# A change to a kernel

A Trainium2 kernel in raw Bass. Each change is traced through the code before it is run; then its result is given, and at the end why.

## The inputs

From the reference program:

~~~python
kernel_name = 'mk_seq_postln_d2_jaxref_r4_7f2bab'
~~~

The reference program's inputs, by name, type and shape:

~~~text
L0_attn_x: float32 [4, 1024, 256]
L0_attn_w_qkv: float32 [768, 256]
L0_attn_w_out: float32 [256, 256]
L0_ffn_W_r: float32 [256, 256]
L0_ffn_W_k: float32 [256, 256]
L0_ffn_W_v: float32 [256, 256]
L0_ffn_mu_r: float32 [256]
L0_ffn_mu_k: float32 [256]
L1_attn_Wq: float32 [256, 256]
L1_attn_bq: float32 [256]
L1_attn_Wk: float32 [256, 256]
L1_attn_bk: float32 [256]
L1_attn_Wv: float32 [256, 256]
L1_attn_bv: float32 [256]
L1_attn_Wo: float32 [256, 256]
L1_attn_bo: float32 [256]
L1_attn_random_features: float32 [16, 64]
L1_ffn_ln1_g: float32 [256]
L1_ffn_ln1_b: float32 [256]
L1_ffn_Wqkv: float32 [256, 768]
L1_ffn_Wproj: float32 [256, 256]
L1_ffn_ln2_g: float32 [256]
L1_ffn_ln2_b: float32 [256]
L1_ffn_Wgate: float32 [256, 8]
L1_ffn_W1: float32 [8, 256, 1024]
L1_ffn_b1: float32 [8, 1024]
L1_ffn_W2: float32 [8, 1024, 256]
L1_ffn_b2: float32 [8, 256]
~~~

## The kernel

This version passes the check below. Parts that the changes do not touch are left out, as marked.

~~~python
from collections import namedtuple
from contextlib import ExitStack
import numpy as np
import concourse.bass as bass
from concourse import mybir
ALU = mybir.AluOpType
ACT = mybir.ActivationFunctionType
AX = mybir.AxisListType
F32 = mybir.dt.float32
BF16 = mybir.dt.bfloat16
U32 = mybir.dt.uint32
P = 128
B, T, D = 4, 1024, 256
NT = T // P
NC = D // P
H, HD = 16, 16
HG = 4
NG = H // HG
WINDOW = 64
HALF = HD // 2
SCALE = HD ** -0.5
SLOTS = 6
KS = SLOTS * HD
KM = KS + 3
WQ = P + WINDOW
E_, F_, TOPK = 8, 1024, 2
N = B * T
CAP = 2 * N // E_
NF = F_ // P
CT = CAP // P
# ... lines 31 to 36 stand in the diff
def semaphores(nc, ctx, prefix, names):
    made = {n: ctx.enter_context(nc.semaphore(f"{prefix}_{n}")) for n in names.split()}
    return named(dict(made, all=[h for n, h in made.items() if not n.endswith("_gathered")]))
def clear(nc, sems):
    with nc.Block() as block:
        @block.gpsimd
        def _(pool):
            for s in sems.all:
                pool.sem_clear(s)
def dve_chain(dve, sem):
    count = [0]
    def link(ins):
        count[0] += 1
# ... lines 50 to 55 stand in the diff
        def pieces(t, keys):
            if windowed:
                return [((2 * j, 2 * j + 1), 0, 0) for j in range(2)]
            first, last = (0, P * t + P) if keys else (P * t, T)
            cuts = [first] + [c for c in (BANK,) if first < c < last] + [last]
            return [((h,), a, e) for h in range(HG) for a, e in zip(cuts[:-1], cuts[1:])]
        def prep(g):
            out = []
            for k in range(5):
                cuts = [(x, g, k) for x in ("proj", "rot", "high", "rest", "mid", "low")] if k < 4 else []
                turns = [("turn", g, 2 * k - 2), ("turn", g, 2 * k - 1)] if k else []
                out += cuts[:3] + turns[:1] + cuts[3:5] + turns[1:] + cuts[5:]
            return out if g < NG else []
        def maxima(g):
            return [("max", g, t, x) for t in range(NT) for x in pieces(t, True)] + [("rows", g)] if g < NG else []
        def exps(g):
# ... lines 72 to 91 stand in the diff
        for x in steps:
            kind = {"rows": "turn", "rot": "cut", "high": "cut", "rest": "cut", "mid": "cut", "low": "cut"}.get(x[0], x[0])
            self.order[x] = count[kind] = count.get(kind, -1) + 1
            if kind in ("max", "exp", "out"):
                self.bank[x] = len(ring) % self.RING
                self.after[x] = ring[-self.RING] if len(ring) >= self.RING else None
                ring.append(x)
        self.last_exp = {x[1:3]: self.order[x] for x in steps if x[0] == "exp"}
        self.last_values = {x[1:3]: self.order[x] for x in steps if x[0] == "values"}
        self.first = {}
        for x in steps:
            self.first.setdefault((x[0],) + x[1:3] if x[0] == "exp" else x[:2], x)
    def wait_bank(self, eng, x, s):
        y = self.after[x]
        if y is not None:
            eng.wait_ge({"max": s.max_read, "exp": s.exp_done, "out": s.out_read}[y[0]], self.order[y] + 1)
def attention(nc, b, u, s, windowed, x_dram=None):
    plan = Script(windowed)
    order = plan.order
# ... lines 111 to 116 stand in the diff
            if x_dram is not None:
                for h in range(2):
                    sp.dma_start(u.src[:, 4 * h:4 * h + 4, :], x_dram[bass.ds(b, 1), BANK * h:BANK * (h + 1), :]
                                 .rearrange("o (t p) d -> p (o t) d", p=P)).then_inc(s.src_in, 16)
            for g in range(NG):
                sp.wait_ge(s.tr_read, order[("rows", g)] + 1)
                for j in range(3):
                    sp.dma_start(u.qk[g % 3][KS + j:KS + j + 1, 0:HG, :].rearrange("o h (t q) -> o (h t) q", q=P),
                                 u.mrow[32 * j:32 * j + 32, :]).then_inc(s.m_rows, 16)
            sp.wait_ge(s.m_rows, 48 * NG)
        @block.tensor
# ... lines 128 to 145 stand in the diff
                        out = u.pj[:, 0:384].rearrange("p (a t c) -> p a t c", a=3, t=2)[:, :, t, :]
                        for c in range(NC):
                            ins = pe.matmul(out, u.xt[:, c, P * (2 * k + t):P * (2 * k + t + 1)],
                                            w_sb[:, c, g, :].rearrange("p (a c) -> p a c", a=3),
                                            start=(c == 0), stop=(c == NC - 1))
                    ins.then_inc(s.pj_ready, 1)
                elif kind == "turn":
                    t = x[2]
                    if n:
                        pe.wait_ge(s.tr_read, n)
                    pe.wait_ge(s.cut, order[("low", g, t // 2)] + 1)
                    pe.wait_ge(s.repeated, 4 * g + t // 2 + 1)
                    st = u.stack[(t // 2) % 2]
                    for h in range(2 * HG):
                        ins = pe.transpose(u.tr[0:KS, h, :], st[:, h // HG, (t % 2) * HG + h % HG, :], u.id16[:, :])
                    ins.then_inc(s.tr_ready, 1)
                elif kind == "rows":
                    pe.wait_ge(s.tr_read, n)
                    pe.wait_ge(s.m_parts, g + 1)
# ... lines 165 to 172 stand in the diff
                        k0, w = max(0, P * t - WINDOW), min(WQ, P * t + P)
                        out = heads_in_bank(x, w)
                        pe.matmul(out, u.id16[:, :], u.mask_q[:, :, WQ - w:WQ], start=True, stop=True,
                                  skip_group_check=True)
                        for h in heads:
                            ins = pe.matmul(out[:, h % 2, :], q[0:KS, h, P * t:P * t + P], q[0:KS, HG + h, k0:k0 + w],
                                            start=False, stop=True, skip_group_check=True)
                    else:
                        h, last = heads[0], e == P * t + P
                        if last:
                            pe.matmul(r[:, P * t - a:P * t - a + P], u.id16[:, :], u.causal_q[:, :], start=True,
                                      stop=True, skip_group_check=True)
                        ins = pe.matmul(r[:, 0:e - a], q[0:KS, h, P * t:P * t + P], q[0:KS, HG + h, a:e],
                                        start=not last, stop=True, skip_group_check=True)
                    ins.then_inc(s.max_ready, 1)
                elif kind == "exp":
                    t, (heads, a, e) = x[2:]
                    if t == 0:
                        pe.wait_ge(s.m_rows, 48 * (g + 1))
                    plan.wait_bank(pe, x, s)
                    r = u.psum[:, plan.bank[x], :]
                    if windowed:
                        q0, w = P * t, min(WQ, T - P * t)
                        out = heads_in_bank(x, w)
                        pe.matmul(out, u.id16[:, :], u.mask_k[:, :, 0:w], start=True, stop=True,
                                  skip_group_check=True)
                        for h in heads:
                            ins = pe.matmul(out[:, h % 2, :], q[0:KM, HG + h, P * t:P * t + P], q[0:KM, h, q0:q0 + w],
                                            start=False, stop=True, skip_group_check=True)
                    else:
                        h, first = heads[0], a == P * t
                        if first:
                            pe.matmul(r[:, 0:P], u.id16[:, :], u.causal_k[:, :], start=True, stop=True,
                                      skip_group_check=True)
                        ins = pe.matmul(r[:, 0:e - a], q[0:KM, HG + h, P * t:P * t + P], q[0:KM, h, a:e],
                                        start=not first, stop=True, skip_group_check=True)
                    ins.then_inc(s.exp_ready, 1)
                elif kind == "values":
                    t, (a, e) = x[2:]
                    pe.wait_ge(s.exp_done, plan.last_exp[(g, t)] + 1)
                    if t == 0 and g:
                        pe.wait_ge(s.o_read, g)
                    first = a in (0, BANK) and (t == 0 or a > P * t) if windowed else t == 0
                    shift = P * t if windowed else 0
                    for h in range(HG):
                        ins = pe.matmul(u.ot[32 * h:32 * h + 32, a:e], u.v[g % 3][:, t, h, :],
                                        u.probs[t % 2][:, h, a - shift:e - shift], start=first, stop=True,
                                        tile_position=(0, 32 * h), skip_group_check=True)
                    ins.then_inc(s.pv_done, 1)
                elif kind == "out":
                    pe.wait_ge(s.o_read, g + 1)
                    plan.wait_bank(pe, x, s)
                    for t in range(4):
                        ins = pe.transpose(u.psum[:, plan.bank[x], P * t:P * t + P],
                                           u.ot_sb[:, BANK * x[2] + P * t:BANK * x[2] + P * t + P], u.id32[:, :])
# ... lines 228 to 236 stand in the diff
                    else:
                        act.activation(u.xt[:, c, BANK * h:BANK * h + BANK], u.psum[:, 2 * c + h, :], ACT.Identity,
                                       scale=u.ln1g[:, c:c + 1], bias=u.ln1b[:, c:c + 1]).then_inc(s.xt_read, 1)
            for x in plan.steps:
                kind, g = x[:2]
                n = order.get(x)
                if kind == "exp":
                    t, (heads, a, e) = x[2:]
                    act.wait_ge(s.exp_ready, n + 1)
                    if plan.first[x[:3]] == x and NT * g + t >= 2:
                        back = divmod(NT * g + t - 2, NT)
                        act.wait_ge(s.pv_done, plan.last_values[back] + 1)
                    if windowed:
                        w = min(WQ, T - P * t)
                        act.activation(u.probs[t % 2][:, heads[0]:heads[0] + 2, 0:w], heads_in_bank(x, w),
                                       ACT.Exp, scale=SCALE).then_inc(s.exp_done, 1)
# ... lines 253 to 258 stand in the diff
                    act.activation(u.qk[g % 3][0:KS, :, P * t:P * t + P], u.tr[0:KS, :, :], ACT.Copy
                                   ).then_inc(s.tr_read, 1)
                elif kind == "rows":
                    act.wait_ge(s.tr_ready, n + 1)
                    if g:
                        act.wait_ge(s.m_rows, 48 * g)
                    act.activation(u.mrow[0:KS, :], u.tr[0:KS, 0, :], ACT.Copy).then_inc(s.tr_read, 1)
                elif kind == "collect":
                    act.wait_ge(s.pv_done, plan.last_values[(g, NT - 1)] + 1)
                    if g:
                        act.wait_ge(s.out_ready, 2 * g)
                    act.activation(u.ot_sb[:, :], u.ot[:, :], ACT.Copy).then_inc(s.o_read, 1)
        @block.vector
        def _(dve):
            link = dve_chain(dve, s.chain)
            def rotate(x):
                _, g, k = x
                i = order[x]
                dve.wait_ge(s.pj_ready, i + 1)
                if i:
                    dve.wait_ge(s.cut, order[("rot", (i - 1) // 4, (i - 1) % 4)] + 1)
                src = u.pj[:, 0:256].rearrange("p (a y) -> p a y", a=2)
                table = (slice(None), slice(2 * k, 2 * k + 2), slice(None))
                cos = u.cos[table].rearrange("p t y -> p (t y)").unsqueeze(1).broadcast_to([P, 2, P])
                sin = u.sin[table].rearrange("p t (h d) -> p (t h) d", d=HD)
                dve.tensor_tensor(u.ra[:, :, :], src, cos, ALU.mult)
                halves = src.rearrange("p a (h d) -> p a h d", d=HD)
                for y in range(2):
                    dve.tensor_tensor(u.rb[:, :, :].rearrange("p a (h d) -> p a h d", d=HD)[:, :, :, HALF * y:HALF * y + HALF],
                                      halves[:, :, :, HALF * (1 - y):HALF * (1 - y) + HALF],
                                      sin[:, :, HALF * y:HALF * y + HALF].unsqueeze(1).broadcast_to([P, 2, 2 * HG, HALF]),
                                      ALU.mult)
                dve.tensor_copy(u.v[g % 3][:, 2 * k:2 * k + 2, :, 0:HD].rearrange("p t h d -> p (t h) d"),
                                u.pj[:, 256:384].rearrange("p (h d) -> p h d", d=HD)).then_inc(s.pj_read, 1)
            def cut(x):
                kind, g, k = x
                st = u.stack[k % 2][:, :, :, :].rearrange("p a x (s d) -> p (a x) s d", d=HD)
                rot = u.rot[:, :, :].rearrange("p a (h d) -> p (a h) d", d=HD)
                rest = u.rest[:, :, :].rearrange("p a (h d) -> p (a h) d", d=HD)
                half = 2 * HG
                if order[x]:
                    dve.wait_ge(s.cut, order[x])
                if kind == "rot":
                    dve.wait_ge(s.pj_read, order[("proj", g, k)] + 1)
                    ins = dve.tensor_tensor(u.rot[:, :, :], u.ra[:, :, :], u.rb[:, :, :], ALU.add)
                elif kind == "high":
                    i = 4 * g + k - 2
                    if i >= 0:
                        dve.wait_ge(s.tr_ready, order[("turn", i // 4, 2 * (i % 4) + 1)] + 1)
                    ins = dve.tensor_copy(st[:, :, 0, :], rot)
                elif kind == "rest":
                    ins = dve.tensor_tensor(rest, rot, st[:, :, 0, :], ALU.subtract)
                elif kind == "mid":
                    ins = dve.tensor_copy(st[:, :, 3, :], rest)
                else:
                    dve.tensor_tensor(st[:, 0:half, 5, :], rest[:, 0:half, :], st[:, 0:half, 3, :], ALU.subtract)
                    ins = dve.tensor_tensor(st[:, half:2 * half, 2, :], rest[:, half:2 * half, :],
                                            st[:, half:2 * half, 3, :], ALU.subtract)
                ins.then_inc(s.cut, 1)
            def parts_of_maxima(g):
                dve.wait_ge(s.max_read, max(order[y] for y in plan.steps if y[:2] == ("max", g)) + 1)
                m = u.mneg[:, :, :]
                if not windowed:
                    link(dve.tensor_tensor(m[:, :, 4:NT], m[:, :, 4:NT], u.mhalf[:, :, :], ALU.min))
                m = m.rearrange("p h t -> p (h t)")
                if g:
                    dve.wait_ge(s.tr_ready, order[("rows", g - 1)] + 1)
                link(dve.tensor_copy(u.mparts[:, 0:32], m))
                link(dve.tensor_tensor(u.mrest[:, :], m, u.mparts[:, 0:32], ALU.subtract))
                link(dve.tensor_copy(u.mparts[:, 32:64], u.mrest[:, :]))
                dve.tensor_tensor(u.mparts[:, 64:96], u.mrest[:, :], u.mparts[:, 32:64], ALU.subtract
                                  ).then_inc(s.m_parts, 1)
                dve.wait_ge(s.m_parts, g + 1)
            for x in plan.steps:
                kind, g = x[:2]
                n = order.get(x)
                if kind == "proj":
                    rotate(x)
                elif kind in ("rot", "high", "rest", "mid", "low"):
                    cut(x)
                elif kind == "max":
                    t, (heads, a, e) = x[2:]
                    dve.wait_ge(s.max_ready, n + 1)
                    if windowed:
                        ins = dve.tensor_reduce(u.mneg[:, heads[0]:heads[0] + 2, t], heads_in_bank(x, min(WQ, P * t + P)),
                                                AX.X, ALU.max, negate=True)
                    else:
                        h = heads[0]
                        out = u.mneg[:, h, t:t + 1] if e == P * t + P else u.mhalf[:, h, t - 4:t - 3]
                        ins = dve.tensor_reduce(out, u.psum[:, plan.bank[x], 0:e - a], AX.X, ALU.max, negate=True)
                    ins.then_inc(s.max_read, 1)
                elif kind == "rows":
                    parts_of_maxima(g)
                elif kind == "out":
                    y = x[2]
                    dve.wait_ge(s.out_ready, n + 1)
                    r = u.psum[:, plan.bank[x], :].rearrange("p (t h x) -> p t h x", t=4, h=HG)
                    if n:
                        dve.wait_ge(s.out_read, n)
                    link(dve.reciprocal(u.rden[:, :, :], r[:, :, :, HD]))
                    dve.tensor_tensor(
                        u.o[:, 4 * y:4 * y + 4, HG * HD * g:HG * HD * (g + 1)].rearrange("p t (h d) -> p t h d", h=HG),
                        r[:, :, :, 0:HD], u.rden[:, :, :].unsqueeze(3).broadcast_to([P, 4, HG, HD]),
# ... lines 362 to 376 stand in the diff
def constants():
    inv = 1.0 / 10000.0 ** (np.arange(0, HD, 2, dtype=np.float32) / HD)
    angle = (np.arange(T, dtype=np.float32)[:, None] * inv.astype(np.float32)).astype(np.float32)
    cos, sin = np.cos(angle), np.sin(angle)
    def by_tile(x):
        return np.tile(x.reshape(NT, P, HD).transpose(1, 0, 2), HG).astype(np.float32)
    p, w, f = np.arange(P)[:, None], np.arange(WQ)[None], np.arange(P)[None]
    behind = p + WINDOW - w
    mask_q = np.where((behind >= 0) & (behind < WINDOW), 0.0, NEG)
    ahead = w - p
    mask_k = np.where((ahead >= 0) & (ahead < WINDOW), 0.0, NEG)
    return {
        "c_cos": by_tile(np.concatenate([cos, cos], -1)),
        "c_sin": by_tile(np.concatenate([-sin, sin], -1)),
        "c_id32": np.eye(P, dtype=np.float32),
        "c_tables": np.concatenate(
            [np.eye(P), mask_q, mask_q, mask_k, mask_k, np.where(f <= p, 0.0, NEG), np.where(f >= p, 0.0, NEG),
             f >= p], 1).astype(np.float32),
        "c_blocks": (p // HD == f // HD).astype(np.float32),
        "c_iota": np.repeat(np.arange(E_, dtype=np.float32)[None], P, 0),
        "c_token": (P * np.arange(NT)[None] + p).astype(np.uint32),
    }
def sbuf(nc, ctx, made, name, shape, dtype=F32):
    made[name] = ctx.enter_context(nc.sbuf_tensor(f"b_{name}", shape, dtype))
def attention_buffers(nc, ctx, u):
    sbuf(nc, ctx, u, "cos", [P, NT, HG * HD])
    sbuf(nc, ctx, u, "sin", [P, NT, HG * HD])
    sbuf(nc, ctx, u, "id16", [P, P], BF16)
    sbuf(nc, ctx, u, "mask_q", [P, 2, WQ], BF16)
    sbuf(nc, ctx, u, "mask_k", [P, 2, WQ], BF16)
    sbuf(nc, ctx, u, "causal_q", [P, P], BF16)
    sbuf(nc, ctx, u, "causal_k", [P, P], BF16)
    sbuf(nc, ctx, u, "src", [P, NT, D])
    sbuf(nc, ctx, u, "xt", [P, NC, T])
    sbuf(nc, ctx, u, "o", [P, NT, D])
    for name in "ra rb rot rest".split():
        sbuf(nc, ctx, u, name, [P, 2, P])
    sbuf(nc, ctx, u, "mneg", [P, HG, NT])
    sbuf(nc, ctx, u, "mhalf", [P, HG, NT - 4])
    sbuf(nc, ctx, u, "mrest", [P, HG * NT])
    sbuf(nc, ctx, u, "mparts", [P, KS], BF16)
    sbuf(nc, ctx, u, "mrow", [P, P], BF16)
    sbuf(nc, ctx, u, "ot_sb", [P, T])
    sbuf(nc, ctx, u, "rden", [P, 4, HG])
    for name, shape, dtype, n in (("stack", [P, 2, 2 * HG, KS], BF16, 2), ("qk", [P, 2 * HG, T], BF16, 3),
                                  ("v", [P, NT, HG, 32], F32, 3), ("probs", [P, HG, T], F32, 2)):
        for i in range(n):
            sbuf(nc, ctx, u, f"{name}{i}", shape, dtype)
        u[name] = [u[f"{name}{i}"] for i in range(n)]
    psum = u["psum"]
    u["ot"] = psum[:, 4:6, :].rearrange("p a x -> p (a x)")
    u["pj"] = psum[:, 6, :]
    u["tr"] = psum[:, 7, :].bitcast(BF16).rearrange("p (h x) -> p h x", x=P)
def norm_variance(dve, link, y, u, s):
    for t in range(NT):
        ins = dve.bn_stats(u.bn[:, t, :], y[:, t, :])
    link(ins)
    for t in range(NT):
        ins = dve.bn_aggr(u.mv[:, t, :], u.bn[:, t, :])
    link(ins)
    dve.tensor_scalar(u.var[:, :], u.mv[:, :, 1], EPS, None, ALU.add).then_inc(s.var_ready, 1)
def norm_root(act, u, s, k):
    act.wait_ge(s.var_ready, k + 1)
    act.activation(u.lnv[:, :], u.var[:, :], ACT.Ln).then_inc(s.ln_done, 1)
    act.wait_ge(s.ln_done, k + 1)
    act.activation(u.root[:, :], u.lnv[:, :], ACT.Exp, scale=-0.5).then_inc(s.root_ready, 1)
def norm_apply(dve, link, y, out, u, s, k):
    dve.wait_ge(s.root_ready, k + 1)
    link(dve.tensor_tensor(u.nt[:, :], u.root[:, :], u.root[:, :], ALU.mult))
    link(dve.tensor_tensor(u.nt[:, :], u.nt[:, :], u.var[:, :], ALU.mult))
    link(dve.tensor_scalar(u.nt[:, :], u.nt[:, :], -0.5, 1.5, ALU.mult, ALU.add))
    link(dve.tensor_tensor(u.rstd[:, :], u.root[:, :], u.nt[:, :], ALU.mult))
    for t in range(NT):
        ins = dve.tensor_scalar(out[:, t, :], y[:, t, :], u.mv[:, t, 0:1], u.rstd[:, t:t + 1],
                                ALU.subtract, ALU.mult)
    return ins
NORM_SEMS = " var_ready ln_done root_ready chain "
def turn_tiles(pe, src, u, s):
    for c in range(NC):
        for h in range(2):
# ... lines 457 to 459 left out
def take_turned(act, dst, u, s, k, gain=None, offset=None):
    for c in range(NC):
        for h in range(2):
            act.wait_ge(s.turned, 4 * k + 2 * c + h + 1)
            d = dst[:, c, BANK * h:BANK * h + BANK]
            if gain is None:
                act.activation(d, u.psum[:, 2 * c + h, :], ACT.Copy).then_inc(s.taken, 1)
# ... lines 467 to 561 left out
def linear_attention(nc, u, s):
    with nc.Block() as block:
# ... lines 564 to 599 left out
        def _(act):
# ... lines 601 to 609 left out
            act.activation(u.mt[:, :, :].rearrange("p c x -> p (c x)"), u.psum[:, 5, 0:D], ACT.Copy).then_inc(s.m_done, 1)
            act.wait_ge(s.a_ready, 1)
            act.activation(u.am[:, :, :].rearrange("p c x -> p (c x)"), u.psum[:, 6, :], ACT.Copy).then_inc(s.a_done, 1)
# ... lines 613 to 615 left out
        def _(pool):
            pool.wait_ge(s.turned, 4)
            pool.tensor_tensor(u.src[:, :, :], u.src[:, :, :], u.bo[:, :].unsqueeze(1).broadcast_to([P, NT, D]),
                               ALU.add).then_inc(s.res_ready, 1)
        @block.vector
        def _(dve):
# ... lines 622 to 628 left out
            for k in range(4):
                dve.wait_ge(s.k_ready, k + 1)
                dve.tensor_tensor(u.kx[:, 2 * k:2 * k + 2, :], bank_pair(u, 4 + k % 2),
                                  u.bk[:, :].unsqueeze(1).broadcast_to([P, 2, D]), ALU.add).then_inc(s.k_add, 1)
# ... lines 633 to 635 left out
                dve.tensor_tensor(u.y[:, 2 * k:2 * k + 2, :], bank_pair(u, 6 + k % 2),
                                  u.bv[:, :].unsqueeze(1).broadcast_to([P, 2, D]), ALU.add).then_inc(s.v_done, 1)
# ... lines 638 to 645 left out
            dve.tensor_tensor(u.kvm[:, :, :], u.psum[:, 4, 0:D].rearrange("p (c x) -> p c x", c=NC),
                              u.blocks[:, :].unsqueeze(1).broadcast_to([P, NC, P]), ALU.mult).then_inc(s.kvm_done, 1)
# ... lines 648 to 660 left out
def route(nc, b, u, s, z_dram, x4_dram, slots_dram):
    with nc.Block() as block:
# ... lines 663 to 672 left out
        def _(pe):
# ... lines 674 to 688 left out
            for t in range(NT):
# ... lines 690 to 693 left out
                ins = pe.matmul(out, u.ones16[:, :], u.before[:, :], start=False, stop=True)
# ... lines 695 to 703 left out
        def _(dve):
# ... lines 705 to 717 left out
            dve.tensor_tensor(u.gexp[:, :, :], lg[:, :, :], top[:, :, 0:1].broadcast_to([P, NT, E_]), ALU.subtract
# ... lines 719 to 723 left out
            for k in range(TOPK):
                ins = dve.tensor_tensor(u.is_it[:, k, :, :], u.iota[:, :].unsqueeze(1).broadcast_to([P, NT, E_]),
                                        u.expert[:, k, :].unsqueeze(2).broadcast_to([P, NT, E_]), ALU.is_equal)
# ... lines 727 to 736 left out
            link(dve.tensor_tensor(u.gate[:, :, :], u.gate[:, :, :], u.gsum[:, :].unsqueeze(1).broadcast_to([P, TOPK, NT]),
# ... lines 738 to 753 left out
            link(dve.tensor_tensor(u.before[:, :], u.before[:, :], u.count[:, :], ALU.add))
# ... lines 755 to 773 left out
def experts(nc, i, u, s, z_dram, w1_dram, w2_dram, b2_dram, y_dram):
    with nc.Block() as block:
# ... lines 776 to 801 left out
        def _(pe):
            def turn(j):
# ... lines 804 to 812 left out
            for j in range(2):
                turn(j)
# ... lines 815 to 854 left out
        def _(dve):
# ... lines 856 to 858 left out
            for q in range(CT):
# ... lines 860 to 863 left out
                dve.tensor_tensor(u.ye[q % 2][:, :, :], u.psum[:, 4 + k, :].rearrange("p (t d) -> p t d", t=2),
                                  u.b2b[j][:, :].unsqueeze(1).broadcast_to([P, 2, D]), ALU.add).then_inc(s.y_done, 1)
    clear(nc, s)
COMBINE_SEMS = "sliced x4_in r0_gathered r1_gathered r2_gathered r3_gathered r4_gathered r5_gathered r6_gathered r7_gathered sum_done out_ready out_done" + NORM_SEMS
def combine(nc, b, u, s, x4_dram, y_dram, out_dram):
    gathered = (s.r0_gathered, s.r1_gathered, s.r2_gathered, s.r3_gathered, s.r4_gathered, s.r5_gathered,
                s.r6_gathered, s.r7_gathered)
    with nc.Block() as block:
        @block.gpsimd
        def _(pool):
            pool.wait_ge(s.sliced, 1)
            for t in range(NT):
                for k in range(TOPK):
                    pool.indirect_dma_start(
                        out=u.rows[:, TOPK * t + k, :], out_offset=None, in_=y_dram,
                        in_offset=bass.IndirectOffsetOnAxis(ap=u.at[:, k, t:t + 1], axis=0),
# ... lines 880 to 884 left out
        def _(dve):
            link = dve_chain(dve, s.chain)
            dve.tensor_copy(u.at[:, :, :], u.read_at[:, :, bass.ds(b * NT, NT)]).then_inc(s.sliced, 1)
            link(dve.tensor_copy(u.gate[:, :, :], u.gates[:, :, bass.ds(b * NT, NT)]))
            dve.wait_ge(s.x4_in, 16)
            for t in range(NT):
                dve.wait_ge(gathered[t], 16 * TOPK * (b + 1))
                for k in range(TOPK):
                    dve.scalar_tensor_tensor(u.y[:, t, :], u.rows[:, TOPK * t + k, :], u.gate[:, k, t:t + 1],
# ... lines 894 to 915 left out
def layer_buffers(nc, ctx, u):
    for name in "wout wr wk0 wv0 wq1 wk1 wv1 wo1 wproj".split():
        sbuf(nc, ctx, u, name, [P, NC, D])
    sbuf(nc, ctx, u, "wqkv0", [P, NC, NG, 192])
    sbuf(nc, ctx, u, "wqkv1", [P, NC, NG, 192])
# ... lines 921 to 932 left out
    for name, shape, dtype in (
# ... lines 934 to 936 left out
            ("gsum", [P, NT], F32), ("count", [P, E_], F32), ("chosen", [P, NT, E_], BF16), ("before", [P, E_], BF16),
# ... lines 938 to 950 left out
def set_up(nc, ctx, made, a, slots_dram):
# ... lines 952 to 958 left out
    count = len(names) + 4 + P // HD
# ... lines 960 to 962 left out
    with nc.Block() as block:
        @block.sync
        def _(sp):
# ... lines 966 to 970 left out
            for j in range(P // HD):
                sp.dma_start(u.rft[:, HD * j:HD * j + HD], a["rft"]).then_inc(loaded, 16)
# ... lines 973 to 976 left out
        def _(dve):
            dve.memset(u.no_token[:, :], 0).then_inc(zeroed, 1)
            for i in range(3):
                dve.memset(u.v[i][:, :, :, HD:32], 1.0)
                dve.memset(u.qk[i][KS:KS + 32, HG:2 * HG, :], 1.0)
            dve.memset(u.before[:, :], 0.0)
            dve.memset(u.ones16[:, :], 1.0)
            dve.wait_ge(loaded, 16 * (count + 1))
            for i, t in enumerate(bf16_tables):
# ... lines 986 to 1010 left out
def two_layers(nc, a, out):
    slots_dram = nc.dram_tensor("slots", (E_ * CAP, 1), U32, kind="Internal").ap()
    z_dram = nc.dram_tensor("normed", (N, D), F32, kind="Internal").ap()
    x4_dram = nc.dram_tensor("before_last_norm", (N, D), F32, kind="Internal").ap()
    y_dram = nc.dram_tensor("expert_rows", (E_ * CAP, D), F32, kind="Internal").ap()
    with ExitStack() as ctx:
# ... lines 1017 to 1037 left out
        with ExitStack() as layer:
# ... lines 1039 to 1055 left out
            sbuf(nc, layer, made, "rows", [P, TOPK * NT, D])
            sbuf(nc, layer, made, "at", [P, TOPK, NT], U32)
            u = named(made)
            first = layer.enter_context(nc.semaphore("first_expert_in"))
            table_of_slots(nc, ctx, u, slots_dram)
            with nc.Block() as block:
                @block.sync
                def _(sp):
                    sp.dma_start(u.b1[:, :], a["b1"]).then_inc(first, 16)
                    load_expert(sp, 0, 0, u, a["W1"], a["W2"], first)
                    sp.wait_ge(first, 48)
# ... lines 1067 to 1070 left out
def kernel(**inputs):
# ... lines 1072 to 1074 left out
    def rows(w):
# ... lines 1076 to 1078 left out
    def grouped(w):
        return np.ascontiguousarray(w.reshape(NC, P, 3, NG, HG * HD).transpose(1, 0, 3, 2, 4).reshape(P, NC, NG, 192))
    by_head = x["L1_ffn_Wqkv"].reshape(D, H, 3, HD).transpose(0, 2, 1, 3)
    arrays = {
        "x": x["L0_attn_x"],
        "wqkv0": grouped(x["L0_attn_w_qkv"].T.reshape(D, 3, H, HD)),
        "wout": rows(x["L0_attn_w_out"].T), "wr": rows(x["L0_ffn_W_r"].T), "wk0": rows(x["L0_ffn_W_k"].T),
        "wv0": rows(x["L0_ffn_W_v"].T), "mur": cols(x["L0_ffn_mu_r"]), "muk": cols(x["L0_ffn_mu_k"]),
        "wq1": rows(x["L1_attn_Wq"]), "wk1": rows(x["L1_attn_Wk"]), "wv1": rows(x["L1_attn_Wv"]),
        "wo1": rows(x["L1_attn_Wo"]), "bq": cols(x["L1_attn_bq"]), "bk": x["L1_attn_bk"][None],
# ... lines 1089 to 1092 left out
        "wqkv1": grouped(by_head), "wproj": rows(x["L1_ffn_Wproj"]), "wgate": rows(x["L1_ffn_Wgate"]),
# ... lines 1094 to 1099 left out
    for name, v in arrays.items():
        sent["in_" + name] = np.ascontiguousarray(v)
        a[name] = nc.dram_tensor("in_" + name, v.shape, mybir.dt.from_np(v.dtype), kind="ExternalInput").ap()
    out = nc.dram_tensor("out", (B, T, D), F32, kind="ExternalOutput").ap()
    two_layers(nc, a, out)
    return run(nc, [sent], core_ids=[0]).results[0]["out"]
~~~

## The check

Each version is built for the chip and then run in the instruction-level simulator with its race detector on. The run must end, and the outputs must be finite and agree with the reference within bounds. A version can fail by a data race, a semaphore race, a deadlock, NaN or inf, wrong values, a read of memory that it has not written, or a refusal by the build. The simulator fills memory that was never written with NaN and refuses most reads of bytes that still belong to an earlier tile.

## Change 1, to the kernel above

~~~diff
--- before.py
+++ after.py
@@ -31,6 +31,7 @@
 NEG = -2.0 ** 100
 EPS = 1e-5
 BANK = 512
+FILLING = 2
 DROPPED = 65536.0
 def named(things):
     return namedtuple("Named", list(things))(*things.values())
@@ -50,6 +51,8 @@
         ins.then_inc(sem, 1)
         dve.wait_ge(sem, count[0])
     return link
+START_WINDOWED = ((-1.0, -0.5), (-0.85, -0.4), (-0.5, 0.0), 0.0)
+START_CAUSAL = ((-1.0, -0.6), (-0.85, -0.2), (-0.5, 0.0), 0.0)
 class Script:
     RING = 4
     def __init__(self, windowed):
@@ -72,20 +75,26 @@
             out = []
             for t in range(NT):
                 mine = [("exp", g, t, x) for x in pieces(t, False)]
-                out += beside((mine, 1.0), (values(g, t - 1), 1.0)) if t else mine
+                out += beside((mine, 0, 1), (values(g, t - 1), 0, 1)) if t else mine
             return out + values(g, NT - 1) + [("collect", g)]
         def values(g, t):
             end = min(T, P * t + WQ) if windowed else T
             cuts = [P * t] + [c for c in (BANK,) if P * t < c < end] + [end]
             return [("values", g, t, x) for x in zip(cuts[:-1], cuts[1:])]
         def beside(*lists):
-            at = [((i + 1) * share / len(x), n, i) for n, (x, share) in enumerate(lists) for i in range(len(x))]
+            at = [(start + (i + 1) * (end - start) / len(x), n, i)
+                  for n, (x, start, end) in enumerate(lists) for i in range(len(x))]
             return [lists[n][0][i] for _, n, i in sorted(at)]
-        steps = prep(0) + beside((maxima(0), 1.0), (prep(1), 1.0))
+        first = START_WINDOWED if windowed else START_CAUSAL
+        parts = [(prep(0), *first[0]), (maxima(0), *first[1]), (prep(1), *first[2])]
         for g in range(NG):
-            before = [("out", g - 1, 0), ("out", g - 1, 1)] if g else []
-            steps += beside((exps(g), 1.0), (maxima(g + 1), 0.85), (prep(g + 2), 0.9), (before, 0.3))
-        steps += [("out", NG - 1, 0), ("out", NG - 1, 1)]
+            parts += [(exps(g), g, g + 1), (maxima(g + 1), g + (first[3] if g == 0 else 0), g + 0.85), (prep(g + 2), g, g + 0.9)]
+            parts += [([("out", g, 0), ("out", g, 1)], g + 1, g + 1.3)]
+        steps, held = [], []
+        for x in beside(*[x for x in parts if x[0]]):
+            (held if x[0] in ("max", "rows") else steps).append(x)
+            while held and (held[0][0] == "rows" or ("turn", *held[0][1:3]) in steps):
+                steps.append(held.pop(0))
         self.steps = steps
         self.order, self.bank, self.after = {}, {}, {}
         count, ring = {}, []
@@ -111,6 +120,12 @@
     w_sb = u.wqkv0 if windowed else u.wqkv1
     def heads_in_bank(x, w):
         return u.psum[:, plan.bank[x], 0:2 * WQ].rearrange("p (h w) -> p h w", h=2)[:, :, 0:w]
+    def repeats(i):
+        st = u.stack[i % 2][:, :, :, :].rearrange("p a x (s d) -> p a x s d", d=HD)
+        q, k = st[:, 0, :, :, :], st[:, 1, :, :, :]
+        return (((q[:, :, 1:3, :], q[:, :, 0:1, :].broadcast_to([P, 2 * HG, 2, HD])),
+                 (k[:, :, 4:6, :], k[:, :, 0:1, :].broadcast_to([P, 2 * HG, 2, HD]))),
+                ((q[:, :, 4, :], q[:, :, 3, :]), (k[:, :, 1, :], k[:, :, 3, :])))
     with nc.Block() as block:
         @block.sync
         def _(sp):
@@ -128,18 +143,19 @@
         def _(pe):
             if x_dram is not None:
                 pe.wait_ge(s.src_in, 32)
-            for c in range(NC):
-                for h in range(2):
+            for h in range(2):
+                for c in range(NC):
                     for t in range(4):
                         i = pe.transpose(u.psum[:, 2 * c + h, P * t:P * t + P],
                                          u.src[:, 4 * h + t, P * c:P * c + P], u.id32[:, :])
                     i.then_inc(s.xt_ready, 1)
-            pe.wait_ge(s.xt_read, 4)
             for x in plan.steps:
                 kind, g = x[:2]
                 q, n = u.qk[g % 3], order.get(x)
                 if kind == "proj":
                     k = x[2]
+                    if n < 4:
+                        pe.wait_ge(s.xt_read, 2 if n < 2 else 4)
                     if n:
                         pe.wait_ge(s.pj_read, n)
                     for t in range(2):
@@ -165,8 +181,7 @@
                     pe.transpose(u.tr[0:KS, 0, :], u.mparts[:, :], u.id16[:, :]).then_inc(s.tr_ready, 1)
                 elif kind == "max":
                     t, (heads, a, e) = x[2:]
-                    if plan.first[x[:2]] == x:
-                        pe.wait_ge(s.tr_read, order[("turn", g, NT - 1)] + 1)
+                    pe.wait_ge(s.tr_read, order[("turn", g, t)] + 1)
                     plan.wait_bank(pe, x, s)
                     r = u.psum[:, plan.bank[x], :]
                     if windowed:
@@ -228,9 +243,9 @@
                     ins.then_inc(s.out_ready, 1)
         @block.scalar
         def _(act):
-            for c in range(NC):
-                for h in range(2):
-                    act.wait_ge(s.xt_ready, 2 * c + h + 1)
+            for h in range(2):
+                for c in range(NC):
+                    act.wait_ge(s.xt_ready, 2 * h + c + 1)
                     if windowed:
                         act.activation(u.xt[:, c, BANK * h:BANK * h + BANK], u.psum[:, 2 * c + h, :], ACT.Copy
                                        ).then_inc(s.xt_read, 1)
@@ -253,6 +268,12 @@
                     else:
                         act.activation(u.probs[t % 2][:, heads[0], a:e], u.psum[:, plan.bank[x], 0:e - a],
                                        ACT.Exp, scale=SCALE).then_inc(s.exp_done, 1)
+                elif kind in ("high", "mid") and g < FILLING:
+                    act.wait_ge(s.cut, order[x] + 1)
+                    for d, y in repeats(4 * g + x[2])[kind == "mid"]:
+                        ins = act.activation(d, y, ACT.Copy)
+                    if kind == "mid":
+                        ins.then_inc(s.repeated, 1)
                 elif kind == "turn":
                     t = x[2]
                     act.wait_ge(s.tr_ready, n + 1)
@@ -362,15 +383,14 @@
                         ALU.mult).then_inc(s.out_read, 1)
         @block.gpsimd
         def _(pool):
-            for i in range(4 * NG):
-                st = u.stack[i % 2][:, :, :, :].rearrange("p a x (s d) -> p a x s d", d=HD)
-                q, k = st[:, 0, :, :, :], st[:, 1, :, :, :]
+            for i in range(4 * FILLING, 4 * NG):
                 pool.wait_ge(s.cut, order[("high", i // 4, i % 4)] + 1)
-                pool.tensor_copy(q[:, :, 1:3, :], q[:, :, 0:1, :].broadcast_to([P, 2 * HG, 2, HD]))
-                pool.tensor_copy(k[:, :, 4:6, :], k[:, :, 0:1, :].broadcast_to([P, 2 * HG, 2, HD]))
+                for d, x in repeats(i)[0]:
+                    pool.tensor_copy(d, x)
                 pool.wait_ge(s.cut, order[("mid", i // 4, i % 4)] + 1)
-                pool.tensor_copy(q[:, :, 4, :], q[:, :, 3, :])
-                pool.tensor_copy(k[:, :, 1, :], k[:, :, 3, :]).then_inc(s.repeated, 1)
+                for d, x in repeats(i)[1]:
+                    ins = pool.tensor_copy(d, x)
+                ins.then_inc(s.repeated, 1)
     clear(nc, s)
 ATT_SEMS = ("src_in xt_ready xt_read pj_ready pj_read cut repeated tr_ready tr_read "
             "max_ready max_read m_parts m_rows exp_ready exp_done pv_done o_read out_ready out_read chain")
~~~

### Trace

1. The hunks in order.
   - `FILLING = 2`: a new constant.
   - `START_WINDOWED` and `START_CAUSAL`: start and end places for `prep(0)`, `maxima(0)`, `prep(1)`.
   - `Script`: `beside` takes (list, start, end). All parts are sorted in one timeline, and `held` delays "max" and "rows" steps. Ring banks 0-3 follow the new order.
   - `repeats(i)`: the views of `u.stack[i % 2]` become a helper.
   - PE start: transposes run with h outside, and `xt_read` is waited on at "proj".
   - PE "max": waits for its own `turn(g, t)`.
   - ACT start: the same h-outer order on `xt_ready`.
   - ACT: new "high"/"mid" copies for g < 2, incrementing `repeated`.
   - GpSimd: the loop starts at i = 8.

2. Timeline. `prep(g)` has 6 + 3*8 + 2 = 32 entries. Windowed `prep(0)` steps by 1/64 from -1 and ends at -0.5. `prep(1)` ends at -0.5 + 32*0.5/32 = 0.0 exactly, and `prep(2)` begins at 0.9/32. `exps(g)` ends at exactly g+1, with `collect` last. `out(g)` sits at g+1.15 and g+1.3, after `collect(g)` and before `collect(g+1)`, as the ACT wait `out_ready, 2 * g` needs. The last pair lands at 4.15 and 4.3, so nothing is dropped. `if x[0]` removes the empty `prep(4)`, `prep(5)` and `maxima(4)`.

3. Can `held` lose or misorder steps? It is first in, first out. A max `("max", g, t, piece)` is released once `("turn", g, t)` is in `steps`, and "rows" once it is at the head. For g = 0 the turns end at -0.5 (windowed) or -0.6 (causal), before the last maxima at -0.4 or -0.2, so the list empties and `rows(0)` precedes `exps(0)`. For g = 1, `maxima(1)` starts after 0.0, when every turn of `prep(1)` is present. For g = 3, the turns end at 1.9 and the maxima start after 2. Closed.

4. Are the keys of an early max present? Windowed max t reads columns P*t-64 to P*t+128; causal max t reads 0 to P*t+128. Both lie in turns up to t. `pe.wait_ge(s.tr_read, order[("turn", g, t)] + 1)` covers them because ACT evicts turns in order. Later turns write columns from P*(t+1), which are disjoint from those reads.

5. PSUM banks at the start. The xt transposes fill banks 2c+h, that is 0 and 2 for h = 0, then 1 and 3. The removed `pe.wait_ge(s.xt_read, 4)` guarded their reuse. In the windowed order `turn(0,0)` is entry 10, at -0.844, and `proj(0,2)` is entry 15, at -0.766. `maxima(0)` has 17 entries, so its first three sit at -0.824, -0.797 and -0.771. PE therefore issues maxes into banks 0, 1 and 2 before the wait for 4 in `proj(0,2)`. Can bank 1 be overwritten before ACT reads it? The first max needs `tr_read` at 1. ACT makes that increment only in its step loop, after all four xt copies on the same queue. The Trainium skill page on PSUM gives the ScalarE queue as strict FIFO, so those copies precede the turn eviction whose completion PE awaits. Closed by the `tr_read` wait.

6. Projections. `proj(0,0)` and `proj(0,1)` read tokens 0-511, the h = 0 half for both c. ACT's first two increments of `xt_read` are exactly (h=0, c=0) and (h=0, c=1), so the value 2 suffices. `proj(0,2)` and `proj(0,3)` wait for 4. Later projections follow on PE. ACT waits `2 * h + c + 1` = 1, 2, 3, 4, matching PE's new order.

7. ACT copies. For `high(0,0)`, ACT waits for `cut` at its order + 1, then fills q slots 1-2 and k slots 4-5 from slot 0. For `mid`, q slot 4 and k slot 1 come from slot 3, and the last copy increments `repeated`. DVE "low" writes q slot 5 and k slot 2, so no overlap exists. The operands are bf16 SBUF views with at most three free dimensions, and a step-0 input is an ordinary read. Copy preserves bf16 values.

8. Is the stack free when ACT writes? DVE `high` for i >= 2 waits `tr_ready` of the second turn of i-2, and ACT's copy follows that `high`. For i = 7 the turn is (1,3), which precedes it in the order. Reads of slots by `turn` wait for `low` through `cut` and for `repeated >= 4 * g + t // 2 + 1`: 1 for the first, 8 for `turn(1,6)`.

9. `repeated` now has two incrementing engines. Can GpSimd's i = 8 increment arrive before ACT's i = 7, so that the wait for 8 passes with a half-filled stack? DVE `high(2,0)` itself waits, besides `cut`, only for `turn(1,5)`, which needs `repeated` at 7. However, `rot(2,0)` follows `rotate`, which waits `pj_ready` from `proj(2,0)`. PE reaches that after `turn(1,6)` and `turn(1,7)`, since `prep(1)` ends at 0.0 and `prep(2)` starts later. Both turns wait for 8, reachable only with ACT's eighth increment. So the chain ACT i=7, PE, `proj(2,0)`, DVE `cut`, GpSimd i=8 is complete.

10. Deadlock. ACT now blocks on `cut`, so its wait must name work that does not depend on later ACT steps. PE, ACT and DVE walk one list. `turn` waits on `low` and `mid` of the same k, earlier in `prep`. `high(1,1)` waits on `turn(0,7)`, which ends `prep(0)`. Bank waits name earlier ring entries. GpSimd depends only on `cut`, and PE's waits on i >= 8 come after that k's `mid`. No wait points forward.

11. Reuse of `qk[g % 3]` and `v[g % 3]`. `prep(3)` overwrites set 0 after 1.0, and `exps(0)` with its values ends at 1.0. `rotate(3,0)` needs `proj(3,0)`, and PE matmuls complete in program order by the Trainium skill's TensorE page, so the last read of `v[0]` is done. `turn(3,·)` is evicted after the PE transpose, likewise later than the exps. `mneg` is rewritten for g+1 after `rows(g)` on DVE itself. `mrow` keeps its `m_rows` wait. This also closes.

12. Weighing. No fault was established. The riskiest accesses are the early max matmuls into banks 0-2, closed by the `tr_read` wait behind ACT's FIFO xt copies, and the handover of `repeated`, closed by `turn(1,7)` preceding `proj(2,0)`. Numerics are unchanged except for the copying engine. The forecast is a pass, with some doubt left for lines not printed.

Verdict before the run: it passes the check (chance of passing: 88 in 100).

### Result

The version passed the check.

## Why change 1 passed

A near version deadlocked:

~~~text
DeadlockException: Deadlock detected!
simulate(): machine quiescent with 30 timeline(s) still parked — deadlock:
  core 0 I-1492: parked on SemWait { wait: SyncWait { sync_type: semaphore, id: 105, ant_name: Some("att_cut"), wait_mode: sem_ge_imm, wait_value: Some(17), wait_reg: None }, receive_overhead_ns: 8 }
  core 0 I-163: parked on SemWait { wait: SyncWait { sync_type: semaphore, id: 108, ant_name: Some("att_tr_read"), wait_mode: sem_ge_imm, wait_value: Some(9), wait_reg: None }, receive_overhead_ns: 0 }
[cut]
~~~

From that version to this one:

~~~diff
--- before.py
+++ after.py
@@ -91,5 +91,9 @@
             parts += [(exps(g), g, g + 1), (maxima(g + 1), g + (first[3] if g == 0 else 0), g + 0.85), (prep(g + 2), g, g + 0.9)]
             parts += [([("out", g, 0), ("out", g, 1)], g + 1, g + 1.3)]
-        steps = beside(*[x for x in parts if x[0]])
+        steps, held = [], []
+        for x in beside(*[x for x in parts if x[0]]):
+            (held if x[0] in ("max", "rows") else steps).append(x)
+            while held and (held[0][0] == "rows" or ("turn", *held[0][1:3]) in steps):
+                steps.append(held.pop(0))
         self.steps = steps
         self.order, self.bank, self.after = {}, {}, {}
~~~

PE waits for every max with `pe.wait_ge(s.tr_read, order[("turn", g, t)] + 1)`. That `turn` is issued by PE itself, so it must stand earlier in `steps`. Sorting by time alone does not give that. Windowed `prep(0)` puts `turn(0,4)` at entry 26, -1 + 26/64 = -0.594. Entry 9 of 17 in `maxima(0)`, the first max of t = 4, lies at -0.85 + 9*0.45/17 = -0.612, before it. The line `while held and (held[0][0] == "rows" or ("turn", *held[0][1:3]) in steps):` keeps the max back until the turn is in the list.

The near version used the raw sort. PE would wait for `tr_read` 5 ahead of the transpose that leads to it. DVE would stop at the same max, before `high(0,3)` at -0.609, leaving `cut` at 16. The message fits. A wait for `att_cut` 17 is likely ACT at `high(0,3)`, whose order is 16. A wait for `att_tr_read` 9 is likely the sync queue at `rows(0)`, order 8. The message is cut, so PE's own wait is not printed. The rule comes from the code: an engine cannot await its own later step. The causal times keep each max after its turn.

On a chip. No chip run of this version is shown, and a pass in the simulator leaves that open.

The trace in hindsight. The forecast was right. Step 3 decided it: a max is released "once `("turn", g, t)` is in `steps`". Its gap is one of emphasis: step 3 asks whether steps are lost or misordered, step 10 says "No wait points forward" without naming the max-to-turn wait, and step 12 ranks the bank reuse first. The collision at t = 4 was never computed. Recounted and correct: 32 entries in `prep`, 17 windowed maxima, `turn(0,0)` at -0.844, `proj(0,2)` at -0.766, `turn(1,5)` needing `repeated` at 7 and `turn(1,6)` at 8. The pass supports steps 5 and 9, on the simulator only. Step 12's doubt rested on left-out lines.

To carry over. When steps shared by several engine queues are ordered by computed times, compute the times of each pair in which one step waits for another of the same queue, and find the line that forces the producer first.
